# A change to a kernel

A Trainium2 kernel in raw Bass. Each change is traced through the code before it is run; then its result is given, and at the end why.

## The inputs

The reference program's inputs, by name, type and shape:

~~~text
x: float32 [128, 64, 384]
adj: float32 [128, 64, 64]
L0_gnn_Wl: float32 [2, 384, 384]
L0_gnn_bl: float32 [2, 384]
L0_gnn_Ws: float32 [2, 384, 384]
L0_gnn_bs: float32 [2, 384]
L0_gnn_Wr: float32 [2, 384, 384]
L0_gnn_br: float32 [2, 384]
L0_gnn_ln_w: float32 [2, 384]
L0_gnn_ln_b: float32 [2, 384]
L1_gnn_W_left: float32 [2, 384, 384]
L1_gnn_W_right: float32 [2, 384, 384]
L1_gnn_W_lin: float32 [2, 384, 384]
L1_gnn_b_lin: float32 [2, 384]
L1_gnn_ln_a: float32 [2, 384]
L1_gnn_ln_b: float32 [2, 384]
L2_gnn_Wq: float32 [384, 384]
L2_gnn_Wk: float32 [384, 384]
L2_gnn_Wv: float32 [384, 384]
L2_gnn_bv: float32 [384]
L2_gnn_Wo: float32 [384, 384]
L2_gnn_bo: float32 [384]
L3_gnn_Wq: float32 [384, 384]
L3_gnn_bq: float32 [384]
L3_gnn_Wk: float32 [384, 384]
L3_gnn_bk: float32 [384]
L3_gnn_Wv: float32 [384, 384]
L3_gnn_bv: float32 [384]
L3_gnn_beta: float32 []
~~~

## The kernel

This version passes the check below. Parts that the changes do not touch are left out, as marked.

~~~python
from contextlib import ExitStack
import concourse.bass as bass
from concourse import mybir
F32 = mybir.dt.float32
F32R = mybir.dt.float32r
ALU = mybir.AluOpType
ACT = mybir.ActivationFunctionType
AX = mybir.AxisListType
P = 128
S = 64
D = 384
KC = D // P
T = 4
R = T * P
GRAPHS = R // S
H = 12
HD = D // H
HP = P // HD
PAIRS = H // 2
DEN = D
DV = D + 1
RING = 3
SLOTS = 9
LATE_SLOTS = 7
SLOT = [0, 1, 2, 3, 4, 5, 6, 7, 8, 0, 1, 2, 3, 4, 5, 6, 0, 1, 2]
LOADED_BY = [9, 15, 19, 19]
class Steps:
    def __init__(self, eng, sem, per_body):
        self.eng, self.sem, self.per_body = eng, sem, per_body
    def begin(self, i):
        self.base, self.k = i * self.per_body, 0
    def mark(self, ins):
        self.k += 1
        ins.then_inc(self.sem, 1)
        return self.base + self.k
    def after(self, ins):
        self.eng.wait_ge(self.sem, self.mark(ins))
    def end(self):
        assert self.k == self.per_body, (self.k, self.per_body)
class Shared:
    pass
def count(value):
    return max(value, 0) if isinstance(value, int) else value
def in_turns(eng, turns, body):
    body(0, turns == 1)
    if turns > 2:
        with eng.Fori(1, turns - 1) as i:
            body(i, False)
    if turns > 1:
        body(turns - 1, True)
def split_weights(sh, eng, part, first, end):
    for k in range(first, end):
        if part == "hi":
            eng.wait_ge(sh.w_in[k % 2], 16 * (k // 2 + 1))
            eng.tensor_copy(sh.whi[SLOT[k]][:, :, :], sh.stage[k % 2][:, :, :]).then_inc(sh.whi_done, 1)
        else:
            eng.wait_ge(sh.whi_done, k + 1)
            eng.tensor_tensor(sh.wlo[SLOT[k]][:, :, :], sh.stage[k % 2][:, :, :], sh.whi[SLOT[k]][:, :, :],
                              ALU.subtract).then_inc(sh.w_ready, 1)
def load_weights(sh, sync, first, end):
    for k in range(first, end):
        if k >= 2:
            sync.wait_ge(sh.w_ready, k - 1)
        sync.dma_start(sh.stage[k % 2][:, :, :], sh.w_dram[k]).then_inc(sh.w_in[k % 2], 16)
def rows_pass(nc, sh, groups, layer, first_weight, x_in, x_out, adj_d, adjt_d, vec_d):
    iters = groups // 2
    soft = layer == 0
    nvec = 5 if soft else 3
    GAIN, SHIFT = nvec - 2, nvec - 1
    NPROJ = 12 if soft else 4
    NROW = 8 if soft else 4
    scale = float(D) ** -0.5
    weight_end = LOADED_BY[layer]
    weight_from = 0 if layer == 0 else LOADED_BY[layer - 1]
    at_start = 3 if soft else 0
    def weights_of_slot(i, s):
        if not (isinstance(i, int) and i == 0):
            return 0, 0
        first = weight_from + at_start + 2 * s
        return min(first, weight_end), min(first + 2, weight_end)
    with ExitStack() as ctx:
        tag = f"l{layer}_"
        def sb(name, shape, dt=F32):
            return ctx.enter_context(nc.sbuf_tensor(tag + name, shape, dt))
        def sem(name):
            return ctx.enter_context(nc.semaphore(tag + name))
        vec = sb("vec", [P, 2, nvec, D])
        x = [sb(f"x{a}", [P, T, D]) for a in "ab"]
        z = [sb(f"z{a}", [P, T, D]) for a in "ab"]
        RW = R + S if soft else R
        hf = sb("hf", [P, KC, RW])
        hhi = sb("hhi", [P, KC, RW], F32R)
        hlo = sb("hlo", [P, KC, RW], F32R)
        e = sb("e", [P, T, 2, S] if soft else [P, T, S])
        dt_ = sb("dt", [P, GRAPHS, S])
        craw = sb("craw", [P, T, DV])
        if soft:
            val = sb("val", [P, GRAPHS, DV])
            vdiag = sb("vdiag", [P, T, DV])
            ediag = sb("ediag", [P, T, S])
            adjt = [sb(f"adjt{a}", [P, GRAPHS, S]) for a in "ab"]
            mask = [sb(f"mask{a}", [P, GRAPHS, S]) for a in "ab"]
            dmask = [sb(f"dmask{a}", [P, T, S]) for a in "ab"]
        else:
            val = sb("val", [P, T, DV])
            adjt = [sb(f"adjt{a}", [P, T, S]) for a in "ab"]
            mask = [sb(f"mask{a}", [P, 2, T, S]) for a in "ab"]
            adjn = [sb(f"adjn{a}", [P, T, S]) for a in "ab"]
            mt = sb("mt", [P, 2, KC, R])
            ut = sb("ut", [P, 2, T, S])
        small = sb("small", [P, 16, T])
        stats = sb("stats", [P, T, 6])
# ... lines 113 to 115 left out
        ring = [ctx.enter_context(nc.psum_tensor(f"{tag}ring{k}", [P, 512], F32)) for k in range(RING)]
        scores = [ctx.enter_context(nc.psum_tensor(f"{tag}scores{k}", [P, 512], F32)) for k in range(2)]
        cbank = [ctx.enter_context(nc.psum_tensor(f"{tag}ctx{k}", [P, 512], F32)) for k in range(2)]
        DIAG = small[:, 11, :]
        NMX, ZS, DENS, REC, VAR, RSTD, AA, BB = (small[:, k, :] for k in range(8))
        FV, FR, FB = (small[:, k, :] for k in range(8, 11))
# ... lines 122 to 153 left out
        x_used = sem("x_used")
        y_done = sem("y_done")
        dve_steps = sem("dve_steps")
        final_steps = sem("final_steps")
# ... lines 158 to 160 left out
        def _(sync):
            def load(i, a, g):
                sync.dma_start(x[a][:, :, :], x_in[g]).then_inc(x_loaded[a], 16)
                for b in range(2):
                    half = slice(S * b, S * b + S)
                    sync.dma_start(adjt[a][half, :, :], adjt_d[g] if soft else adjt_d[b][g]).then_inc(adj_loaded[a], 16)
                    if not soft:
                        sync.dma_start(adjn[a][half, :, :], adj_d[b][g]).then_inc(adj_loaded[a], 16)
            def load_vectors(l):
                for k in range(nvec):
                    sync.dma_start(vec[:, l, k, :], vec_d[l][k]).then_inc(vec_in[l], 16)
# ... lines 172 to 178 left out
            def body(i, last):
                for a in range(2):
                    if not last:
                        sync.wait_ge(d_done, 4 * i + 3 + a)
                        sync.wait_ge(mask_done, 2 * i + a + 1)
                        sync.wait_ge(x_used, 2 * i + a + 1)
                        load(i + 1, a, 2 * i + 2 + a)
                    sync.wait_ge(y_done, 2 * i + a + 1)
                    sync.dma_start(x_out[2 * i + a], z[a][:, :, :]).then_inc(stored[a], 16)
            in_turns(sync, iters, body)
# ... lines 189 to 191 left out
        def _(pe):
# ... lines 193 to 217 left out
            def context(n):
                pe.wait_ge(d_done, n + 1)
                pe.wait_ge(v_evac, NROW * (n + 1))
                for t in range(T):
                    pe.wait_ge(c_evac, T * n + max(t - 1, 0))
                    for b in range(2 if soft else 1):
                        out = slice(S * b, S * b + S) if soft else slice(0, P)
                        cols = dt_[:, 2 * t + b, :] if soft else dt_[:, 2 * t:2 * t + 2, :].rearrange("p b i -> p (b i)")
                        mm = nc.tensor.matmul(cbank[t % 2][out, 0:DV], cols, val[:, 2 * t + b if soft else t, :],
                                              start=True, stop=True)
                    mm.then_inc(c_done, 1)
            def slot_soft(n, i, s, a, last):
# ... lines 230 to 239 left out
                def free(k):
                    if isinstance(n, int) and n == 0 and k % T == 0:
                        pe.wait_ge(sh.w_ready, k // T + 1)
                    j = k - RING
                    if T <= j < 2 * T:
                        pe.wait_ge(vd_evac, T * n + j - T + 1)
                    elif j >= 0:
                        pe.wait_ge(v_evac, NROW * n + (j if j < T else j - T) + 1)
                w0 = first_weight + 3 * (s // 2)
                values(n, w0, range(NPROJ - 4), lambda k: ring[k % RING], free)
                pe.wait_ge(e_done, n + 1)
                pe.wait_ge(d_done, n)
# ... lines 252 to 254 left out
                mm.then_inc(et_done, 1)
                values(n, w0, range(NPROJ - 4, NPROJ), lambda k: ring[k % RING], free)
                if not (last and s == 3):
                    transposes(n + 1, 1 - a, s in (0, 3), i + (s == 3), v_evac, NROW * (n + 1) - RING)
                context(n)
            def slot_masked(n, i, s, a, last):
                w0 = first_weight + 3 * (s // 2)
                pe.wait_ge(hi_done, KC * (n + 1))
                for k in range(2 * KC):
                    w, m = SLOT[w0 + k // KC], k % KC
                    if k >= RING:
                        pe.wait_ge(ml_evac, 2 * KC * n + k - RING + 1)
                    terms = [(hh, ww, c) for hh, ww in ((hhi, sh.whi[w]), (hhi, sh.wlo[w]), (hlo, sh.whi[w]))
                             for c in range(KC)]
                    for j, (hh, ww, c) in enumerate(terms):
                        if k == 0 and hh is hlo:
                            pe.wait_ge(lo_done, KC * n + c + 1)
                        mm = nc.tensor.matmul(ring[k % RING][:, :], ww[:, c, m * P:(m + 1) * P], hh[:, c, :],
                                              start=(j == 0), stop=(j == len(terms) - 1))
                    mm.then_inc(ml_done, 1)
                def free(k):
                    pe.wait_ge(c_evac, T * n)
                    if k >= 2:
                        pe.wait_ge(v_evac, NROW * n + k - 1)
                values(n, w0 + 2, range(0, 2), lambda k: cbank[k % 2], free)
                pe.wait_ge(ml_evac, 2 * KC * (n + 1))
                pe.wait_ge(d_done, n)
                for w in range(2):
                    for t in range(T):
                        for c in range(KC):
                            for b in range(2):
                                graph = slice((2 * t + b) * S, (2 * t + b + 1) * S)
                                mm = nc.tensor.matmul(scores[0][S * b:S * b + S, (w * T + t) * S:(w * T + t + 1) * S],
                                                      mt[:, w, c, graph], hf[:, c, graph],
                                                      start=(c == 0), stop=(c == KC - 1))
                mm.then_inc(u_done, 1)
                values(n, w0 + 2, range(2, 4), lambda k: cbank[k % 2], free)
                if not (last and s == 3):
                    transposes(n + 1, 1 - a, s in (0, 3), i + (s == 3))
                context(n)
            pe.wait_ge(sh.const_in, sh.const_count)
            transposes(0, 0, True, 0)
            def body(i, last):
                for s in range(4):
                    n = 4 * i + s
                    if s == 2 or (s == 0 and not soft):
                        pe.wait_ge(sh.w_ready, first_weight + 3 * (s // 2 + 1))
                    (slot_soft if soft else slot_masked)(n, i, s, s % 2, last)
            in_turns(pe, iters, body)
        @block.scalar
        def _(act):
            def chunks(n, from_x):
                for c in range(KC):
                    act.wait_ge(t_done, KC * n + c + 1)
                    act.wait_ge(u_done, n)
                    act.wait_ge(hi_done, count(KC * (n - 1) + c + 1))
                    act.wait_ge(lo_done, count(KC * (n - 1) + c + 1))
                    func = ACT.Copy if from_x else ACT.Relu
                    if soft:
                        nc.scalar.activation(hf[:, c, R:RW], ring[c][:, 0:S], func)
                    nc.scalar.activation(hf[:, c, 0:R], ring[c][:, :], func).then_inc(f_done, 1)
                    if soft:
                        act.wait_ge(v_done, NPROJ * n)
                        nc.scalar.activation(hhi[:, c, R:RW], ring[c][:, 0:S], func)
                        nc.scalar.activation(hhi[:, c, 0:R], ring[c][:, :], func).then_inc(hi_done, 1)
            def apply(n, a, i, s):
                act.wait_ge(ab_done, n + 1)
                if s < 2:
                    act.wait_ge(stored[a], 16 * i)
                for t in range(T):
                    ins = nc.scalar.activation(z[a][:, t, :], craw[:, t, 0:D], ACT.Identity, scale=AA[:, t:t + 1],
                                               bias=BB[:, t:t + 1])
                ins.then_inc(z0_done, 1)
            def final_apply(g, a):
                act.wait_ge(fb_done, g + 1)
                for t in range(T):
                    ins = nc.scalar.activation(z[a][:, t, :], z[a][:, t, :], ACT.Identity, scale=FR[:, t:t + 1],
                                               bias=FB[:, t:t + 1])
                ins.then_inc(y_done, 1)
            def context_out(n):
                for t in range(T):
                    act.wait_ge(c_done, T * n + t + 1)
                    act.wait_ge(z0_done, n)
                    nc.scalar.activation(craw[:, t, :], cbank[t % 2][:, 0:DV], ACT.Copy).then_inc(c_evac, 1)
            def body(i, last):
                for s in range(4):
                    n, a = 4 * i + s, s % 2
                    if soft:
                        act.wait_ge(mx_done, n + 1)
                        act.wait_ge(et_done, n)
                        act.wait_ge(v_ready, n)
                        for t in range(T):
                            nc.scalar.activation(e[:, t, 1, :], scores[0][:, t * S:(t + 1) * S], ACT.Exp,
                                                 bias=NMX[:, t:t + 1], scale=scale)
                            ins = nc.scalar.activation(e[:, t, 0, :], scores[0][:, t * S:(t + 1) * S], ACT.Exp,
                                                       bias=NMX[:, t:t + 1], scale=scale, accum_out=ZS[:, t:t + 1])
                        ins.then_inc(e_done, 1)
                        for t in range(T):
                            act.wait_ge(v_done, NPROJ * n + T + t + 1)
                            act.wait_ge(c_evac, T * n)
                            nc.scalar.activation(vdiag[:, t, 0:D], ring[(T + t) % RING][:, 0:D], ACT.Copy)\
                                .then_inc(vd_evac, 1)
                    else:
                        for k in range(2 * KC):
                            act.wait_ge(ml_done, 2 * KC * n + k + 1)
                            act.wait_ge(u_done, n)
                            nc.scalar.activation(mt[:, k // KC, k % KC, :], ring[k % RING][:, :], ACT.Copy)\
                                .then_inc(ml_evac, 1)
                        act.wait_ge(mx_done, n + 1)
                        nc.scalar.activation(e[:, :, :], ut[:, 0, :, :], ACT.Exp, scale=scale).then_inc(e_done, 1)
                    if not (last and s == 3):
                        chunks(n + 1, s in (0, 3))
                    if soft:
                        if s == 3:
                            final_apply(2 * i, 0)
                        elif s == 0 and not (isinstance(i, int) and i == 0):
                            final_apply(2 * i - 1, 1)
                        apply(n, a, i, s)
                    else:
                        context_out(n)
            chunks(0, True)
            in_turns(act, iters, body)
            if soft:
                final_apply(groups - 1, 1)
        @block.vector
        def _(dve):
            steps = Steps(dve, dve_steps, 4 * (8 if soft else 9))
            mx_step = Steps(dve, mx_steps, 1)
            fsteps = Steps(dve, final_steps, T + 1)
            def high_parts(n):
                for c in range(KC):
                    dve.wait_ge(f_done, KC * n + c + 1)
                    dve.wait_ge(lo_done, KC * n)
                    dve.wait_ge(v_done, NPROJ * n)
                    nc.vector.tensor_copy(hhi[:, c, :], hf[:, c, :]).then_inc(hi_done, 1)
            def values_out(n, l, ks, bank):
                for k in ks:
                    dve.wait_ge(v_done, NPROJ * n + k + 1)
                    dve.wait_ge(c_done, T * n)
                    t, bias = k % T, vec[:, l, k // T, :]
                    if not soft:
                        parts = [(val[:, t, 0:D], slice(0, P))]
                    else:
                        first = 2 * t + (k >= 2 * T)
                        parts = [(val[S * b:S * b + S, (first + b) % GRAPHS, 0:D], slice(S * b, S * b + S)) for b in range(2)]
                    for out, half in parts:
                        ins = nc.vector.tensor_tensor(out, bank(k)[half, 0:D], bias[half, :], ALU.add)
                    ins.then_inc(v_evac, 1)
            def maxima(n):
                dve.wait_ge(u_done, n + 1)
                dve.wait_ge(e_done, n)
                mx_step.begin(n)
                mx_step.after(nc.vector.tensor_reduce(NMX, scores[0][:, 0:T * S].rearrange("p (t j) -> p t j", t=T), AX.X,
                                                      ALU.max))
                nc.vector.tensor_scalar(NMX, NMX, -scale, None, ALU.mult).then_inc(mx_done, 1)
            def tiles_stats(src, n, between):
                for t in range(T if soft else 0):
                    dve.wait_ge(c_done, T * n + t + 1)
                    dve.wait_ge(z0_done, n)
                    dve.wait_ge(vd_done, n + 1)
                    nc.vector.scalar_tensor_tensor(craw[:, t, :], vdiag[:, t, :], DIAG[:, t:t + 1],
                                                   cbank[t % 2][:, 0:DV], ALU.mult, ALU.add).then_inc(c_evac, 1)
                for t in range(T):
                    dve.wait_ge(c_evac, T * n + t + 1)
                    ins = nc.vector.bn_stats(stats[:, t, :], src[:, t, 0:D])
                steps.after(ins)
                between()
                for t in range(T):
                    ins = nc.vector.bn_aggr(aggr[:, t, :], stats[:, t, :])
                steps.after(ins)
            def normalise(n, last):
                def denominators():
                    if soft:
                        nc.vector.scalar_tensor_tensor(DENS, ZS, 1e-10, craw[:, :, DEN], ALU.mult, ALU.add)
                    else:
                        nc.vector.tensor_scalar(DENS, craw[:, :, DEN], 1e-10, None, ALU.add)
                tiles_stats(craw, n, denominators)
                steps.after(nc.vector.reciprocal(REC, DENS))
                steps.after(nc.vector.tensor_tensor(VAR, aggr[:, :, 1], REC, ALU.mult))
                steps.after(nc.vector.tensor_tensor(VAR, VAR, REC, ALU.mult))
                if soft:
                    nc.vector.tensor_scalar(VAR, VAR, 1e-12, None, ALU.add).then_inc(v_ready, 1)
                    if not last:
                        maxima(n + 1)
                    dve.wait_ge(pow_done, n + 1)
                    steps.after(nc.vector.tensor_tensor(AA, RSTD, REC, ALU.mult))
                else:
                    nc.vector.tensor_scalar(VAR, VAR, float(D) / (D - 1), None, ALU.mult).then_inc(v_ready, 1)
                    dve.wait_ge(pow_done, n + 1)
                    steps.after(nc.vector.tensor_scalar(RSTD, RSTD, 1e-3, None, ALU.add))
                    steps.after(nc.vector.reciprocal(RSTD, RSTD))
                    steps.after(nc.vector.tensor_tensor(AA, RSTD, REC, ALU.mult))
                dve.wait_ge(z0_done, n)
                ins = nc.vector.scalar_tensor_tensor(BB, aggr[:, :, 0], -1.0, AA, ALU.mult, ALU.mult)
                ins.then_inc(ab_done, 1)
            def apply(a, n, i, s):
                dve.wait_ge(ab_done, n + 1)
                if s < 2:
                    dve.wait_ge(stored[a], 16 * i)
                for t in range(T):
                    ins = nc.vector.tensor_scalar(z[a][:, t, :], craw[:, t, 0:D], AA[:, t:t + 1], BB[:, t:t + 1],
                                                  ALU.mult, ALU.add)
                ins.then_inc(z0_done, 1)
            def final_sum(n, g, a):
                fsteps.begin(g)
                for t in range(T):
                    dve.wait_ge(z_done, T * n + t + 1)
                    ins = nc.vector.scalar_tensor_tensor(z[a][:, t, :], z[a][:, t, :], 0.0, x[a][:, t, :], ALU.max, ALU.add)
                    if t < T - 1:
                        fsteps.after(ins)
                    else:
                        ins.then_inc(x_used, 1)
                        dve.wait_ge(x_used, g + 1)
                    ins = nc.vector.bn_stats(fstats[:, t, :], z[a][:, t, :])
                fsteps.after(ins)
            def final_stats(n, g, a):
                nc.vector.memset(small[:, 15, :], 0.0)
                for t in range(T):
                    ins = nc.vector.bn_aggr(faggr[:, t, :], fstats[:, t, :])
                fsteps.after(ins)
                nc.vector.tensor_scalar(FV, faggr[:, :, 1], 1e-5, None, ALU.add).then_inc(fv_ready, 1)
            def final_apply(n, g, a):
                dve.wait_ge(fpow_done, g + 1)
                nc.vector.scalar_tensor_tensor(FB, faggr[:, :, 0], -1.0, FR, ALU.mult, ALU.mult).then_inc(fb_done, 1)
                fsteps.end()
                if soft:
                    return
                dve.wait_ge(fb_done, g + 1)
                for t in range(T):
                    ins = nc.vector.tensor_scalar(z[a][:, t, :], z[a][:, t, :], FR[:, t:t + 1], FB[:, t:t + 1],
                                                  ALU.mult, ALU.add)
                ins.then_inc(y_done, 1)
            FINAL = (final_sum, final_stats, final_apply)
            def final_step(k, i, s):
                if s == 3:
                    FINAL[k](4 * i + 2, 2 * i, 0)
                elif s == 0 and not (isinstance(i, int) and i == 0):
                    FINAL[k](4 * i - 1, 2 * i - 1, 1)
            if soft:
                nc.vector.memset(vdiag[:, :, DEN:DEN + 1], 1.0)
            else:
                nc.vector.memset(dt_[:, :, :], 0.0)
            nc.vector.memset(val[:, :, DEN:DEN + 1], 1.0).then_inc(cleared, 1)
            dve.wait_ge(cleared, 1)
            split_weights(sh, dve, "hi", weight_from, weight_from + at_start)
            if soft:
                maxima(0)
            else:
                high_parts(0)
            dve.wait_ge(vec_in[0], 16 * nvec)
            def body(i, last):
                steps.begin(i)
                for s in range(4):
                    n, l, a = 4 * i + s, s // 2, s % 2
                    if s == 2:
                        dve.wait_ge(vec_in[1], 16 * nvec)
                    if soft:
                        values_out(n, l, range(0, 3), lambda k: ring[k % RING])
                        split_weights(sh, dve, "hi", *weights_of_slot(i, s))
                        values_out(n, l, [3], lambda k: ring[k % RING])
                        final_step(0, i, s)
                        values_out(n, l, [8], lambda k: ring[k % RING])
                        final_step(1, i, s)
                        dve.wait_ge(et_done, n + 1)
                        dve.wait_ge(mask_done, 2 * i + a + 1)
                        dve.wait_ge(c_done, T * n)
                        steps.after(nc.vector.tensor_tensor(ediag[:, :, :], e[:, :, 0, :], dmask[a][:, :, :], ALU.mult))
                        steps.after(nc.vector.tensor_reduce(DIAG, ediag[:, :, :], AX.X, ALU.add))
                        values_out(n, l, [9, 10, 11], lambda k: ring[k % RING])
                        nc.vector.tensor_tensor(dt_[:, :, :].rearrange("p g i -> p (g i)"), scores[1][:, :],
                                                mask[a][:, :, :].rearrange("p g i -> p (g i)"), ALU.mult)\
                            .then_inc(d_done, 1)
                        final_step(2, i, s)
                    else:
                        split_weights(sh, dve, "hi", *weights_of_slot(i, s))
                        final_step(0, i, s)
                        final_step(1, i, s)
                        values_out(n, l, range(0, 2), lambda k: cbank[k % 2])
                        final_step(2, i, s)
                        dve.wait_ge(u_done, n + 1)
                        dve.wait_ge(mask_done, 2 * i + a + 1)
                        dve.wait_ge(e_done, n)
                        steps.after(nc.vector.tensor_tensor(ut[:, :, :, :].rearrange("p w t i -> p (w t i)"), scores[0][:, :],
                                                            mask[a][:, :, :, :].rearrange("p w t i -> p (w t i)"),
                                                            ALU.mult))
                        nc.vector.tensor_tensor(ut[:, 0, :, :], ut[:, 0, :, :], ut[:, 1, :, :], ALU.add).then_inc(mx_done, 1)
                        values_out(n, l, range(2, 4), lambda k: cbank[k % 2])
                        dve.wait_ge(e_done, n + 1)
                        dve.wait_ge(c_done, T * n)
                        for b in range(2):
                            half = slice(S * b, S * b + S)
                            ins = nc.vector.tensor_tensor(dt_[half, :, :].rearrange("p (t b) i -> p t b i", b=2)[:, :, b, :],
                                                          e[half, :, :], adjt[a][half, :, :], ALU.mult)
                        ins.then_inc(d_done, 1)
                        if not (last and s == 3):
                            high_parts(n + 1)
                    normalise(n, last and s == 3)
                    if not soft:
                        apply(a, n, i, s)
                steps.end()
            in_turns(dve, iters, body)
            for step in FINAL:
                step(4 * iters - 1, groups - 1, 1)
        @block.gpsimd
        def _(pool):
            steps = Steps(pool, pool_steps, 4 * T + (4 if soft else 0))
            def low_parts(n):
                for c in range(KC):
                    pool.wait_ge(hi_done, KC * n + c + 1)
                    pool.wait_ge(v_done, NPROJ * n)
                    nc.gpsimd.tensor_tensor(hlo[:, c, :], hf[:, c, :], hhi[:, c, :], ALU.subtract).then_inc(lo_done, 1)
            def tri(k):
                return sh.tri[:, k:k + 1, :].broadcast_to([P, T, S])
            def final_power(g):
                pool.wait_ge(fv_ready, g + 1)
                nc.gpsimd.tensor_tensor(FR, FV, sh.power[:, 0, :], ALU.pow).then_inc(fpow_done, 1)
            def masks(i, a):
                g = 2 * i + a
                pool.wait_ge(adj_loaded[a], (32 if soft else 64) * (i + 1))
                if soft:
                    pool.wait_ge(d_done, 4 * i)
                    def by_tile(ap):
                        return ap.rearrange("p (t b) i -> p t (b i)", b=2)
                    steps.after(nc.gpsimd.tensor_tensor(by_tile(mask[a][:, :, :]), by_tile(adjt[a][:, :, :]),
                                                        sh.sides[:, :, :].rearrange("p b i -> p (b i)").unsqueeze(1)
                                                        .broadcast_to([P, T, 2 * S]), ALU.mult))
                    for b in range(2):
                        half = slice(S * b, S * b + S)
                        ins = nc.gpsimd.tensor_tensor(dmask[a][half, :, :], by_tile(adjt[a][half, :, :])[:, :, S * b:S * b + S],
                                                      tri(1)[half], ALU.mult)
                        if b == 0:
                            steps.after(ins)
                else:
                    pool.wait_ge(mx_done, 4 * i)
                    nc.gpsimd.tensor_tensor(mask[a][:, 0, :, :], adjt[a][:, :, :], tri(3), ALU.mult)
                    ins = nc.gpsimd.tensor_tensor(mask[a][:, 1, :, :], adjn[a][:, :, :], tri(2), ALU.mult)
                ins.then_inc(mask_done, 1)
                pool.wait_ge(mask_done, g + 1)
            pool.wait_ge(sh.const_in, sh.const_count)
            split_weights(sh, pool, "lo", weight_from, weight_from + at_start)
            low_parts(0)
            pool.wait_ge(vec_in[0], 16 * nvec)
            def body(i, last):
                steps.begin(i)
                for s in range(4):
                    n, l, a = 4 * i + s, s // 2, s % 2
                    if s == 2:
                        pool.wait_ge(vec_in[1], 16 * nvec)
                    if l == 0:
                        masks(i, a)
                    if s == 3:
                        final_power(2 * i)
                    elif s == 0 and not (isinstance(i, int) and i == 0):
                        final_power(2 * i - 1)
                    if soft:
                        pool.wait_ge(vd_evac, T * (n + 1))
                        nc.gpsimd.tensor_tensor(vdiag[:, :, 0:D], vdiag[:, :, 0:D],
                                                vec[:, l:l + 1, 1, :].broadcast_to([P, T, D]), ALU.add).then_inc(vd_done, 1)
                    split_weights(sh, pool, "lo", *weights_of_slot(i, s))
                    if not (last and s == 3):
                        low_parts(n + 1)
                    pool.wait_ge(v_ready, n + 1)
                    nc.gpsimd.tensor_tensor(RSTD, VAR, sh.power[:, 0 if soft else 1, :], ALU.pow).then_inc(pow_done, 1)
                    pool.wait_ge(z0_done, n + 1)
                    for t in range(T):
                        steps.after(nc.gpsimd.tensor_tensor(z[a][:, t, :], z[a][:, t, :], vec[:, l, GAIN, :], ALU.mult))
                        nc.gpsimd.tensor_tensor(z[a][:, t, :], z[a][:, t, :], vec[:, l, SHIFT, :], ALU.add).then_inc(z_done, 1)
                steps.end()
            in_turns(pool, iters, body)
            final_power(groups - 1)
def heads_pass(nc, sh, groups, layer, first_weight, x_in, x_out, adj_d, rowvec_d, colvec_d, beta_d):
    iters = groups // 2
    project = layer == 2
    nrow = 2 if project else 1
    scale = float(D) ** -0.5 if project else float(HD) ** -0.5
    weight_from, weight_end = LOADED_BY[layer - 1], LOADED_BY[layer]
    WQ, WK, WV, WO = range(first_weight, first_weight + 4)
    def weights_of_slot(n):
        if not isinstance(n, int) or n > 1:
            return 0, 0
        return min(weight_from + 2 * n, weight_end), min(weight_from + 2 * n + 2, weight_end)
    UNITS = KC * T // 2
    HO = HD + 1
    with ExitStack() as ctx:
        tag = f"l{layer}_"
        def sb(name, shape, dt=F32):
            return ctx.enter_context(nc.sbuf_tensor(tag + name, shape, dt))
        def sem(name):
            return ctx.enter_context(nc.semaphore(tag + name))
        def bank(name):
            return ctx.enter_context(nc.psum_tensor(tag + name, [P, 512], F32))
        rowvec = sb("rowvec", [P, nrow, D])
        x = [sb(f"x{a}", [P, T, D]) for a in "ab"]
        z = [sb(f"z{a}", [P, T, D]) for a in "ab"]
        hhi = sb("hhi", [P, KC, R], F32R)
        hlo = sb("hlo", [P, KC, R], F32R)
        q = sb("q", [P, KC, R])
        keys = sb("keys", [P, KC, GRAPHS, HP, S])
        vside = sb("vside", [P, 2, PAIRS, HD])
        val = sb("val", [P, GRAPHS, PAIRS, 2, HO])
        prob = sb("prob", [P, KC, T, HP, S])
        probt = [sb(f"probt{k}", [P, PAIRS, P]) for k in range(2)]
        adjp = [sb(f"adjp{a}", [P, T, S]) for a in "ab"]
        mx = sb("mx", [P, KC, T, HP])
        rec = sb("rec", [P, T, H])
        small = sb("small", [P, 4, T])
        stats = sb("stats", [P, T, 6])
        aggr = sb("aggr", [P, T, 2])
        if project:
            amx = sb("amx", [P, KC, T, HP])
            o = sb("o", [P, T, D])
            ohi = sb("ohi", [P, T, KC, P], F32R)
            olo = sb("olo", [P, T, KC, P], F32R)
        else:
            colvec = sb("colvec", [P, 2, KC])
            beta = sb("beta", [P, 1])
            off = sb("off", [P, T, S])
            on = sb("on", [P, T, S])
            o = None
        ring = [bank(f"ring{k}") for k in range(2)]
        scores = [bank(f"scores{k}") for k in range(2)]
        pt = [bank(f"pt{k}") for k in range(2)]
        ot = [bank(f"ot{k}") for k in range(2)]
        FV, FR, FB = (small[:, k, :] for k in range(3))
        row_banks = (ot[0], ot[1], pt[0])
        output_banks = (ring[0], ring[1], pt[0], pt[1])
        vec_in = sem("vec_in")
        x_loaded = [sem(f"x_loaded{a}") for a in "ab"]
        adj_loaded = [sem(f"adj_loaded{a}") for a in "ab"]
        stored = [sem(f"stored{a}") for a in "ab"]
        cleared = sem("cleared")
        t_done = sem("t_done")
        hi_done = sem("hi_done")
        lo_done = sem("lo_done")
        qk_done = sem("qk_done")
        qk_evac = sem("qk_evac")
        kd_evac = sem("kd_evac")
        v_done = sem("v_done")
        v_evac = sem("v_evac")
        side_done = sem("side_done")
        side_evac = sem("side_evac")
        s_done = sem("s_done")
        s_evac = sem("s_evac")
        mx_done = sem("mx_done")
        sub_done = sem("sub_done")
        exp_done = sem("exp_done")
        pt_done = sem("pt_done")
        pt_evac = sem("pt_evac")
        o_done = sem("o_done")
        n_done = sem("n_done")
        ot_done = project and sem("ot_done")
        ohi_done = project and sem("ohi_done")
# ... lines 707 to 711 left out
        fpow_done = sem("fpow_done")
        y_done = sem("y_done")
        dve_steps = sem("dve_steps")
        final_steps = sem("final_steps")
        mask_steps = None if project else sem("mask_steps")
        block = ctx.enter_context(nc.Block())
        def slots(eng, body):
            def turn(i, last):
                for a in range(2):
                    body(2 * i + a, i, a, isinstance(i, int) and i == 0 and a == 0, last and a == 1)
            in_turns(eng, iters, turn)
        def key_parts(k, heads):
            return [(part, keys[part, k - KC, :, h, :], ring[k % 2][part, :].rearrange("p (g j) -> p g j", j=S))
                    for h in heads for part in [slice(HD * h, HD * h + HD)]]
        @block.sync
        def _(sync):
            def load(a, g):
                sync.dma_start(x[a][:, :, :], x_in[g]).then_inc(x_loaded[a], 16)
                for b in range(2):
                    sync.dma_start(adjp[a][S * b:S * b + S, :, :], adj_d[b][g]).then_inc(adj_loaded[a], 16)
# ... lines 732 to 740 left out
            def store(n, a):
                sync.wait_ge(y_done, n + 1)
                sync.dma_start(x_out[n], z[a][:, :, :]).then_inc(stored[a], 16)
            def body(n, i, a, first, last):
                if not first:
                    store(n - 1, 1 - a)
                if not (isinstance(i, int) and i == iters - 1):
                    sync.wait_ge(s_evac, UNITS * (n + 1))
                    sync.wait_ge(x_used, n + 1)
                    load(a, n + 2)
# ... lines 751 to 756 left out
        def _(pe):
            def rows_transposed(n, i, a, cs):
                pe.wait_ge(x_loaded[a], 16 * (i + 1))
                for c in cs:
                    if c < 2:
                        pe.wait_ge(n_done, count(T * (n - 1)))
                    else:
                        pe.wait_ge(side_evac, count(T * n - 1))
                    for t in range(T):
                        mm = nc.tensor.transpose(row_banks[c][:, t * P:(t + 1) * P], x[a][:, t, c * P:(c + 1) * P],
                                                 sh.ident[:, :])
                    mm.then_inc(t_done, 1)
            def products(out, terms):
                for j, (lhs, rhs) in enumerate(terms):
                    mm = nc.tensor.matmul(out, lhs, rhs, start=(j == 0), stop=(j == len(terms) - 1))
                return mm
            def queries_keys(n, ks):
                for k in ks:
                    w, m = SLOT[WQ + k // KC], k % KC
                    if k >= 2:
                        pe.wait_ge(qk_evac, 2 * KC * n + k - 1)
                        if k - 2 >= KC:
                            pe.wait_ge(kd_evac, KC * n + k - 1 - KC)
                    elif project and not (isinstance(n, int) and n < 2):
                        pe.wait_ge(w_evac, T * (n - 1) - 1 + k)
                    else:
# ... lines 783 to 790 left out
            def row_major(hi, lo, w, out):
                return products(out, [(hh(c), ww[:, c, :])
                                      for hh, ww in ((hi, sh.whi[w]), (hi, sh.wlo[w]), (lo, sh.whi[w]))
                                      for c in range(KC)])
            def values(n, ts):
                for t in ts:
                    if t >= 2:
                        pe.wait_ge(v_evac, T * n + t - 1)
                    elif project:
                        pe.wait_ge(olo_done, count(T * (n - 1) + 2))
                    rows = slice(t * P, (t + 1) * P)
                    row_major(lambda c: hhi[:, c, rows], lambda c: hlo[:, c, rows], SLOT[WV], ring[t % 2][:, 0:D])\
                        .then_inc(v_done, 1)
            def sides(n, ts):
                for t in ts:
                    if project and t == 0:
                        pe.wait_ge(olo_done, T * n)
                    pe.wait_ge(v_evac, T * n + t + 1)
                    if t >= 2:
                        pe.wait_ge(side_evac, T * n + t - 1)
                    nc.tensor.matmul(pt[t % 2][:, 0:PAIRS * HD], sh.swap[:, :],
                                     vside[:, t % 2, :, :].rearrange("p m f -> p (m f)"),
                                     start=True, stop=True).then_inc(side_done, 1)
            def chunk_scores(n, c):
                pe.wait_ge(s_evac, UNITS * n + 2 * c)
                for g in range(GRAPHS):
                    p0, t = S * (g % 2), g // 2
                    mm = nc.tensor.matmul(scores[t // 2][p0:p0 + S, (t % 2) * HP * S:(t % 2 + 1) * HP * S],
                                          q[:, c, g * S:(g + 1) * S], keys[:, c, g, :, :].rearrange("p h j -> p (h j)"),
                                          start=True, stop=True)
                mm.then_inc(s_done, 1)
# ... lines 822 to 833 left out
            def outputs(n, t):
                pe.wait_ge(pt_evac, 2 * (T * n + t + 1))
                pe.wait_ge(n_done, T * n + max(t - 1, 0))
                for b in range(2):
                    rows = slice(S * b, S * b + S)
                    for m in range(PAIRS):
                        mm = nc.tensor.matmul(ot[t % 2][rows, 2 * m * HO:2 * (m + 1) * HO], probt[t % 2][:, m, rows],
                                              val[:, 2 * t + b, m, :, :].rearrange("p h f -> p (h f)"),
                                              start=True, stop=True)
                mm.then_inc(o_done, 1)
            def outputs_transposed(n, ts):
                for t in ts:
                    pe.wait_ge(n_done, T * n + t + 1)
                    for c in range(KC):
                        mm = nc.tensor.transpose(output_banks[t][:, c * P:(c + 1) * P], o[:, t, c * P:(c + 1) * P],
                                                 sh.ident[:, :])
                    mm.then_inc(ot_done, 1)
            def results(n, ts, last):
                if isinstance(n, int) and n == 0:
                    pe.wait_ge(sh.w_ready, WO + 1)
                for t in ts:
                    if t >= 2:
                        pe.wait_ge(w_evac, T * n + t - 1)
                    elif last:
                        pe.wait_ge(olo_done, T * (n + 1))
                    else:
# ... lines 860 to 904 left out
            def high_parts(n, cs):
                for c in cs:
                    act.wait_ge(t_done, KC * n + c + 1)
                    act.wait_ge(v_done, T * n)
                    nc.scalar.activation(hhi[:, c, :], row_banks[c][:, :], ACT.Copy).then_inc(hi_done, 1)
# ... lines 910 to 924 left out
            def sides(n, ts):
                for t in ts:
                    act.wait_ge(side_done, T * n + t + 1)
                    act.wait_ge(o_done, T * n)
                    for p in range(2):
                        half = slice(S * p, S * p + S)
                        ins = nc.scalar.activation(val[half, 2 * t + 1 - p, :, p, 0:HD],
                                                   pt[t % 2][half, 0:PAIRS * HD].rearrange("p (m f) -> p m f", f=HD), ACT.Copy)
                    ins.then_inc(side_evac, 1)
            def exponentials(n, units):
                for k in units:
                    c, u = k // 2, k % 2
                    act.wait_ge(sub_done, UNITS * n + k + 1)
                    e = prob[:, c, 2 * u:2 * u + 2, :, :].rearrange("p t h j -> p (t h j)")
                    nc.scalar.activation(e, e, ACT.Exp).then_inc(exp_done, 1)
            def outputs_high(n):
                for t in range(T):
                    act.wait_ge(ot_done, T * n + t + 1)
                    act.wait_ge(w_done, T * n)
                    nc.scalar.activation(ohi[:, t, :, :].rearrange("p c j -> p (c j)"), output_banks[t][:, 0:D], ACT.Copy)\
                        .then_inc(ohi_done, 1)
# ... lines 946 to 981 left out
        def _(dve):
# ... lines 983 to 985 left out
            def low_parts(n, cs):
                for c in cs:
                    dve.wait_ge(hi_done, KC * n + c + 1)
                    dve.wait_ge(v_done, T * n)
                    nc.vector.tensor_tensor(hlo[:, c, :], row_banks[c][:, :], hhi[:, c, :], ALU.subtract).then_inc(lo_done, 1)
# ... lines 991 to 1009 left out
            def keys_out(n, ks):
                for k in ks:
                    dve.wait_ge(qk_done, 2 * KC * n + k + 1)
                    dve.wait_ge(s_done, KC * n)
                    for part, out, src in key_parts(k, range(HP // 2, HP)):
                        if project:
                            ins = nc.vector.tensor_copy(out, src)
                        else:
                            ins = nc.vector.tensor_scalar(out, src, colvec[part, 1, k - KC:k - KC + 1], None, ALU.add)
                    ins.then_inc(kd_evac, 1)
            def values_out(n, ts):
                bias = rowvec[:, 0, :].rearrange("p (m q f) -> p m q f", q=2, f=HD)
                for t in ts:
                    dve.wait_ge(v_done, T * n + t + 1)
                    dve.wait_ge(side_done, count(T * n + t - 1))
                    dve.wait_ge(o_done, T * n)
                    src = ring[t % 2][:, 0:D].rearrange("p (m q f) -> p m q f", q=2, f=HD)
                    for b in range(2):
                        half = slice(S * b, S * b + S)
                        nc.vector.tensor_tensor(vside[half, t % 2, :, :], src[half, :, 1 - b, :], bias[half, :, 1 - b, :],
                                                ALU.add)
                        ins = nc.vector.tensor_tensor(val[half, 2 * t + b, :, b, 0:HD], src[half, :, b, :],
                                                      bias[half, :, b, :], ALU.add)
                    ins.then_inc(v_evac, 1)
            def additive_mask(i, a):
                dve.wait_ge(adj_loaded[a], 32 * (i + 1))
                if not project:
                    nc.vector.tensor_scalar(off[:, :, :], adjp[a][:, :, :], 0.0, 1.0, ALU.is_gt, ALU.subtract)
                    mask_step.begin(2 * i + a)
                    mask_step.after(nc.vector.tensor_scalar(on[:, :, :], adjp[a][:, :, :], beta[:, 0:1], None, ALU.mult))
                    mask_step.after(nc.vector.scalar_tensor_tensor(adjp[a][:, :, :], off[:, :, :], 9e15, on[:, :, :],
                                                               ALU.mult, ALU.add))
# ... lines 1042 to 1059 left out
            def outputs_low(n, ts):
                for t in ts:
                    dve.wait_ge(ohi_done, T * n + t + 1)
                    dve.wait_ge(w_done, T * n)
                    nc.vector.tensor_tensor(olo[:, t, :, :].rearrange("p c j -> p (c j)"), output_banks[t][:, 0:D],
                                            ohi[:, t, :, :].rearrange("p c j -> p (c j)"), ALU.subtract).then_inc(olo_done, 1)
            def results_out(n, a, ts):
                dve.wait_ge(x_used, n + 1)
                for t in ts:
                    dve.wait_ge(w_done, T * n + t + 1)
                    nc.vector.tensor_tensor(z[a][:, t, :], ring[t % 2][:, 0:D], z[a][:, t, :], ALU.add).then_inc(w_evac, 1)
# ... lines 1071 to 1084 left out
            def final_apply(n, a):
                dve.wait_ge(fpow_done, n + 1)
                fsteps.after(nc.vector.scalar_tensor_tensor(FB, aggr[:, :, 0], -1.0, FR, ALU.mult, ALU.mult))
                for t in range(T):
                    ins = nc.vector.tensor_scalar(z[a][:, t, :], z[a][:, t, :], FR[:, t:t + 1], FB[:, t:t + 1],
                                                  ALU.mult, ALU.add)
                ins.then_inc(y_done, 1)
                fsteps.end()
            nc.vector.memset(keys[:, :, :, :, :], 0.0)
# ... lines 1094 to 1145 left out
        @block.gpsimd
        def _(pool):
            def take_off(n, units):
                for k in units:
                    c, u = k // 2, k % 2
                    ts = slice(2 * u, 2 * u + 2)
                    row = prob[:, c, ts, :, :].rearrange("p t h j -> p (t h) j")
                    pool.wait_ge(mx_done, UNITS * n + k + 1)
                    nc.gpsimd.tensor_tensor(row, row, mx[:, c, ts, :].rearrange("p t h -> p (t h)").unsqueeze(2)
                                            .broadcast_to([P, 2 * HP, S]), ALU.subtract)\
                        .then_inc(sub_done, 1)
            def final_power(n):
                pool.wait_ge(fv_ready, n + 1)
                nc.gpsimd.tensor_tensor(FR, FV, sh.power[:, 0, :], ALU.pow).then_inc(fpow_done, 1)
            pool.wait_ge(vec_in, vecs)
            def body(n, i, a, first, last):
                take_off(n, range(UNITS))
                if project:
                    pool.wait_ge(x_loaded[a], 16 * (i + 1))
                    pool.wait_ge(stored[a], 16 * i)
                    nc.gpsimd.tensor_tensor(z[a][:, :, :], x[a][:, :, :], rowvec[:, 1:2, :].broadcast_to([P, T, D]), ALU.add)\
                        .then_inc(x_used, 1)
                if not first:
                    final_power(n - 1)
                split_weights(sh, pool, "lo", *weights_of_slot(n))
                if not project:
                    for t in range(T):
                        pool.wait_ge(n_done, T * n + t + 1)
                        ins = nc.gpsimd.tensor_tensor(z[a][:, t, :], z[a][:, t, :], x[a][:, t, :], ALU.add)
                    ins.then_inc(x_used, 1)
            slots(pool, body)
            final_power(groups - 1)
def shared(nc, ctx, early, weights, consts):
    sh = Shared()
    def sb(name, shape, dt=F32):
        return ctx.enter_context(nc.sbuf_tensor(name, shape, dt))
    def sem(name):
        return ctx.enter_context(nc.semaphore(name))
# ... lines 1184 to 1191 left out
    for k in range(LATE_SLOTS, SLOTS):
        sh.whi.append(early.enter_context(nc.sbuf_tensor(f"whi{k}", [P, KC, D], F32R)))
        sh.wlo.append(early.enter_context(nc.sbuf_tensor(f"wlo{k}", [P, KC, D], F32R)))
# ... lines 1195 to 1202 left out
        def _(sync):
            for dst, src in zip((sh.ident, sh.swap, sh.tri, sh.sides, sh.power), consts):
                sync.dma_start(dst[:], src).then_inc(sh.const_in, 16)
    return sh
def constants():
    import numpy as np
    j, i = np.arange(P)[:, None] % S, np.arange(S)[None, :]
    tri = np.stack([j > i, j == i, j < i, j >= i], 1).astype(np.float32)
    half = np.arange(P) // S
    sides = np.stack([np.where((half == b)[:, None], tri[:, 0], tri[:, 2]) for b in range(2)], 1)
    power = np.repeat(np.repeat(np.float32([-0.5, 0.5])[None, :, None], P, 0), T, 2)
    eye = np.eye(P, dtype=np.float32)
    return eye, np.roll(eye, S, 0), tri, sides, power
def build(nc, a):
    groups = a["x"].shape[0] // GRAPHS
    def rows(ap):
        return ap.rearrange("(g t b) s d -> g (b s) t d", t=T, b=2)
    def blocks(ap):
        return ap.rearrange("(g t b) i j -> b g i t j", t=T, b=2)
    def vectors(*names):
        return [[a[name][l].partition_broadcast(P) for name in names] for l in range(2)]
    mid = [nc.dram_tensor(f"x{k}", a["x"].shape, F32, kind=a.get("mid_kind", "Internal")).ap() for k in range(1, 4)]
# ... lines 1225 to 1244 left out
def arrays(inputs):
    import numpy as np
    out = {}
    for name, v in inputs.items():
        v = np.ascontiguousarray(v)
        if name.startswith(("L0_gnn_W", "L1_gnn_W", "L2_gnn_W")):
            v = np.ascontiguousarray(np.swapaxes(v, -1, -2))
        out[name] = v.reshape(1) if v.ndim == 0 else v
    out["adjt"] = np.ascontiguousarray(np.swapaxes(out["adj"], 1, 2))
    for name, v in zip(("eye", "swap", "tri", "sides", "power"), constants()):
        out[f"const_{name}"] = v
    return out
def kernel(**inputs):
# ... lines 1258 to 1262 left out
    aps = {name: nc.dram_tensor(name, v.shape, mybir.dt.from_np(v.dtype), kind="ExternalInput").ap()
           for name, v in data.items()}
    aps["out"] = nc.dram_tensor("out", data["x"].shape, F32, kind="ExternalOutput").ap()
# ... lines 1266 to 1269 left out
~~~

## The check

Each version is built for the chip and then run in the instruction-level simulator with its race detector on. The run must end, and the outputs must be finite and agree with the reference within bounds. A version can fail by a data race, a semaphore race, a deadlock, NaN or inf, wrong values, a read of memory that it has not written, or a refusal by the build. The simulator fills memory that was never written with NaN and refuses most reads of bytes that still belong to an earlier tile.

## Change 1, to the kernel above

~~~diff
--- before.py
+++ after.py
@@ -19,7 +19,7 @@
 PAIRS = H // 2
 DEN = D
 DV = D + 1
-RING = 3
+RING = 4
 SLOTS = 9
 LATE_SLOTS = 7
 SLOT = [0, 1, 2, 3, 4, 5, 6, 7, 8, 0, 1, 2, 3, 4, 5, 6, 0, 1, 2]
@@ -365,11 +365,11 @@
                     if not (last and s == 3):
                         chunks(n + 1, s in (0, 3))
                     if soft:
+                        apply(n, a, i, s)
                         if s == 3:
                             final_apply(2 * i, 0)
                         elif s == 0 and not (isinstance(i, int) and i == 0):
                             final_apply(2 * i - 1, 1)
-                        apply(n, a, i, s)
                     else:
                         context_out(n)
             chunks(0, True)
@@ -514,7 +514,6 @@
                         values_out(n, l, [3], lambda k: ring[k % RING])
                         final_step(0, i, s)
                         values_out(n, l, [8], lambda k: ring[k % RING])
-                        final_step(1, i, s)
                         dve.wait_ge(et_done, n + 1)
                         dve.wait_ge(mask_done, 2 * i + a + 1)
                         dve.wait_ge(c_done, T * n)
@@ -524,7 +523,7 @@
                         nc.vector.tensor_tensor(dt_[:, :, :].rearrange("p g i -> p (g i)"), scores[1][:, :],
                                                 mask[a][:, :, :].rearrange("p g i -> p (g i)"), ALU.mult)\
                             .then_inc(d_done, 1)
-                        final_step(2, i, s)
+                        final_step(1, i, s)
                     else:
                         split_weights(sh, dve, "hi", *weights_of_slot(i, s))
                         final_step(0, i, s)
@@ -549,6 +548,8 @@
                         if not (last and s == 3):
                             high_parts(n + 1)
                     normalise(n, last and s == 3)
+                    if soft:
+                        final_step(2, i, s)
                     if not soft:
                         apply(a, n, i, s)
                 steps.end()
@@ -566,8 +567,14 @@
             def tri(k):
                 return sh.tri[:, k:k + 1, :].broadcast_to([P, T, S])
             def final_power(g):
+                pool.wait_ge(y_done, g)
                 pool.wait_ge(fv_ready, g + 1)
                 nc.gpsimd.tensor_tensor(FR, FV, sh.power[:, 0, :], ALU.pow).then_inc(fpow_done, 1)
+            def final_powers(i, s):
+                if s == 3:
+                    final_power(2 * i)
+                elif s == 0 and not (isinstance(i, int) and i == 0):
+                    final_power(2 * i - 1)
             def masks(i, a):
                 g = 2 * i + a
                 pool.wait_ge(adj_loaded[a], (32 if soft else 64) * (i + 1))
@@ -602,10 +609,8 @@
                         pool.wait_ge(vec_in[1], 16 * nvec)
                     if l == 0:
                         masks(i, a)
-                    if s == 3:
-                        final_power(2 * i)
-                    elif s == 0 and not (isinstance(i, int) and i == 0):
-                        final_power(2 * i - 1)
+                    if not soft:
+                        final_powers(i, s)
                     if soft:
                         pool.wait_ge(vd_evac, T * (n + 1))
                         nc.gpsimd.tensor_tensor(vdiag[:, :, 0:D], vdiag[:, :, 0:D],
@@ -613,6 +618,8 @@
                     split_weights(sh, pool, "lo", *weights_of_slot(i, s))
                     if not (last and s == 3):
                         low_parts(n + 1)
+                    if soft:
+                        final_powers(i, s)
                     pool.wait_ge(v_ready, n + 1)
                     nc.gpsimd.tensor_tensor(RSTD, VAR, sh.power[:, 0 if soft else 1, :], ALU.pow).then_inc(pow_done, 1)
                     pool.wait_ge(z0_done, n + 1)
~~~

### Trace

1. The diff in order.
   - `RING` 3→4: PSUM tensors `ring0..3`, every `k % RING`, the `free` waits, and the base passed to `transposes`.
   - Scalar, soft: `apply` now precedes `final_apply`. Touches `z`, `FR`, `FB`, `z0_done`, `y_done`.
   - Vector, soft: `final_step(1)` moves after `d_done`, and `final_step(2)` after `normalise`. Touches `faggr`, `FV`, `FB`, `fsteps`.
   - Pool: `final_power` gains `pool.wait_ge(y_done, g)`. In soft it moves after `low_parts`; in masked it keeps its place.

2. PSUM space. A rows pass holds ring 4 + scores 2 + cbank 2 = 8 banks of 2 KiB, which is 16 KiB per partition. The Trainium skill gives PSUM 8 banks per partition, so it fits exactly. The heads pass already uses 8 (ring, scores, pt, ot), so `shared` holds no bank across it.

3. Soft ring, slot n, k = 0..11 onto banks 0,1,2,3 three times.
   - k=4: j=0, waits `v_evac` 8n+1, the evacuation of k=0. k=7 waits 8n+4, k=3.
   - k=8: j=4, so `vd_evac` 4n+1, matching the Scalar read `ring[(T + t) % RING]` at t=0, bank 0. k=11 waits 4n+4.
   - `values_out` uses the same `k % RING`. All agree.

   Does k=3 lose a wait? With 3 banks it waited `v_evac`; now j=-1 and `free` waits for nothing. Bank 3 was last used by k=11 of slot n-1. Before slot n the PE ran `context(n-1)`, which has `pe.wait_ge(v_evac, NROW * (n + 1))`, there 8n, and that includes k=11. Closed. For n=0 the bank is fresh.

4. Transposes into ring 0..2. The base is now 8(n+1)-4. Vector's `v_evac` order is k=0,1,2,3,8,9,10,11, so k=8 in bank 0 is the 5th: 8n+5 = base+1. Bank 1 is 8n+6 and bank 2 is 8n+7. The body of `transposes` is left out; the argument follows the new occupancy in the same way as the old one (k=9 was 8n+6 = base+1 with RING 3).

5. Masked ring, six k onto banks 0,1,2,3,0,1. k=4 waits `ml_evac` 6n+1. k=3 waits for nothing, but bank 3's previous reader was k=3 of slot n-1, and that slot waited `ml_evac` 6n in full. Banks 0..2 held transposes, whose reader is Scalar `chunks`; `hi_done` KC*(n+1) follows `f_done`. Good.

6. Scalar order. Previously `z0_done` came after `final_apply` on the Scalar queue, so a wait on it also covered the reads of `FR` and `FB`. That cover is gone. What orders the next writes?
   - `FR` for g: Pool waits `y_done` ≥ g, which needs `final_apply(g-1)` complete. That call itself waited `fb_done` g, so Vector's read of `FR` is also done.
   - `FB` for g: Vector waits `fpow_done` g+1, incremented only after Pool passed that `y_done` wait. Transitively ordered.
   - `FV` for g+1: Vector had waited `fpow_done` g+1 in `final_step(2)`, after Pool's read of `FV`.

   All three are covered, g=0 with a zero wait.

7. `z` buffers. At s=0, `apply` writes `z[0]` and `final_apply` updates `z[1]`; at s=3 they are reversed. They are disjoint. At s=1 `apply` waits `stored[1]` 16i, whose store needs `y_done` 2i, given by `final_apply(2i-1)` in Scalar slot 4i, already issued. At s=0 `stored[0]` 16i needs `final_apply(2i-2)`, Scalar slot 4i-1. No self-block.

8. Vector steps. `fsteps` counts T in `final_sum` (3 inside, 1 after) and 1 in `final_stats`: 5 = T+1, and `end()` remains in `final_apply`. `fstats` and `faggr` have no other printed writer between the parts. `bn_aggr` still follows the waited stats, and `FV` follows `fsteps.after`. `steps` marks keep their order and number.

9. Deadlock, slot n=4i with g=2i-1, middle trip i=1 (n=4, g=1).
   - Pool: masks, `vd_evac` 20, `low_parts(5)`, then `y_done` 1, `fv_ready` 2.
   - `low_parts(5)` needs Scalar `chunks(5)`, hence PE `transposes(5)` and `x[1]` reloaded. That load needs `x_used` 2 from Vector `final_sum` in slot 4, before anything new, and sync passing `y_done` 1.
   - `y_done` 1 comes from `final_apply(0)` at the end of Scalar slot 3, needing `fb_done` 1 from Vector after `normalise(3)`. Does `normalise(3)` reach its end? It waits `pow_done` 4; Pool slot 3 runs `final_power(0)` with `y_done` 0 and `fv_ready` 1, which Vector gives after `d_done`, ahead of `normalise(3)`.
   - `fv_ready` 2 is given in Vector slot 4 after `d_done`, which does not wait for Pool's power. Pool then gives `fpow_done` 2 and `pow_done` 5. Vector finishes `normalise(4)` and `final_step(2)`; Scalar gets `ab_done` 5, then `fb_done` 2.

   Every edge points to earlier work.

10. Slot s=3 and `maxima(n+1)`. `normalise(3)` waits `u_done` 5, from PE slot 4 after `transposes(4)`. That needs `x[0]`, loaded after `x_used` 1 from `final_sum` in Vector slot 3 and after `d_done` 3; sync's preceding step in that body waits only on loads. Scalar `chunks(4)` stands before `apply(3)`, so it is not held by `ab_done`. Clear, although the lines of `slot_soft` that produce `u_done` are partly left out.

11. Last trip. `low_parts` is skipped at the last s=3, and `final_powers` still runs there. After the loop Pool waits `y_done` groups-1, from `final_apply(groups-2)` at the last Scalar s=3, which Vector's in-loop `final_step(2)` feeds. Then `FINAL` on Vector and Scalar's trailing `final_apply` complete the chain.

12. Masked pass with the new wait. `y_done` is incremented by Vector's `final_apply(g-1)` in an earlier s=0 or s=3 slot, and that needs only `fpow_done` g. Pool in a later slot finds it or gets it. One engine increments `y_done` in each pass, so the new wait is not ambiguous.

13. Weighing. No unordered access, cycle or overflow was found. The riskiest new accesses are bank 3 at k=3, closed by the `v_evac` wait in `context`, and the `FB`/`FR` reuse, closed by `pool.wait_ge(y_done, g)`. The remaining doubt lies in the left-out `transposes` and `slot_soft`. The forecast is a pass.

Verdict before the run: it passes the check (chance of passing: 87 in 100).

### Result

The version passed the check.

## Why change 1 passed

A near version failed with a data race:

~~~text
RaceCondition: Single-core race (core 0)
WRITE(l0_small) without proper synchronization with prior op READ(l0_small) which is Activation instruction #953, but this WRITE is only synchronized with Activation instructions through #952.
Prior Instruction I-3344 : ACT Activation wait:S[l0_fb_done]>=15 out=[dt.float32@l0_za_set:[[1536, 128], [1, 384]]] in=[dt.float32@l0_za_set:[[1536, 128], [1, 384]], dt.float32@l0_small_set+40:[[64, 128], [1, 1]], dt.float32@l0_small_set+36:[[64, 128], [1, 1]], 0] func=ActivationFunctionType.Identity 
[cut]
~~~

From that version to this one:

~~~diff
--- before.py
+++ after.py
@@ -568,4 +568,5 @@
                 return sh.tri[:, k:k + 1, :].broadcast_to([P, T, S])
             def final_power(g):
+                pool.wait_ge(y_done, g)
                 pool.wait_ge(fv_ready, g + 1)
                 nc.gpsimd.tensor_tensor(FR, FV, sh.power[:, 0, :], ALU.pow).then_inc(fpow_done, 1)
~~~

The weakest place is the reuse of `FR` and `FB` in the last turn. Soft Scalar now runs `apply(n, a, i, s)` before `final_apply`, so the `z0_done` increment no longer covers the latter's reads. Within the loop, Pool's `pool.wait_ge(vd_evac, T * (n + 1))` is met by a Scalar instruction queued after the earlier `final_apply`. The `final_power(groups - 1)` after the loop has no such wait: the last Scalar increment Pool waited on is `z0_done` from `apply`.

The near version's message fits that spot. I-3344 waits `l0_fb_done`>=15, so g=14. It writes `l0_za` at t=0 and reads `l0_small` at +36 (`FR`) and +40 (`FB`). Cover stops at #952, likely the last instruction of `apply`, one before it. The writer is cut from the message; Pool's `FR` write for g=15 is likely, and it matches the tail call if there are 16 groups.

The one added line, `pool.wait_ge(y_done, g)`, waits for the increment on the last instruction of `final_apply(g-1)`. Vector's `FB` write is ordered behind it by `fpow_done`. The original kernel was protected because `final_apply` preceded `apply`, so `z0_done` covered it. The rule, that a write must be synchronised with earlier reads of the bytes, comes from the message.

On a chip. No chip run of this version is shown, and a pass in the simulator leaves that open.

The trace in hindsight. The forecast was right. Step 6 decided it: it saw that `z0_done` no longer covers the `FR` and `FB` reads and closed this with the `y_done` wait. It did not single out the call after the loop, where printed lines give no other cover; in the loop `vd_evac` also orders the reuse.

Step 10 is false in "sync's preceding step in that body waits only on loads": in the printed body the waits for a=0 come first, and on trip i≥1 the step before them is the previous body's store, waiting `y_done` 2i. That wait is met by `final_apply(2i-1)` in Scalar slot 4i, so the conclusion stands.

Steps 4 and 10 leaned on left-out lines of `transposes` and `slot_soft`; the pass settles those doubts for this simulator run.

To carry over. When one engine's instructions are reordered around a semaphore increment, list the reads and writes that increment used to cover and find what else orders each. Check the call after the loop separately, since waits inside the loop body may cover every turn but that one.
